# A change to a kernel

A Trainium2 kernel in raw Bass. Each change is traced through the code before it is run; then its result is given, and at the end why.

## The inputs

From the reference program:

~~~python
kernel_name = 'mk_seq_preln_d2_jaxref_r4_9aa738'
~~~

The reference program's inputs, by name, type and shape:

~~~text
L0_attn_x: float32 [4, 512, 512]
L0_attn_W_qkv: float32 [1536, 512]
L0_attn_W_o: float32 [512, 512]
L0_ffn_w1: float32 [1365, 512]
L0_ffn_w3: float32 [1365, 512]
L0_ffn_w2: float32 [512, 1365]
L1_attn_W_xproj: float32 [160, 512]
L1_attn_W_dt: float32 [512, 128]
L1_attn_b_dt: float32 [512]
L1_attn_A_log: float32 [512, 16]
L1_attn_D_param: float32 [512]
L1_ffn_ln1_w: float32 [512]
L1_ffn_ln2_w: float32 [512]
L1_ffn_kv_d_w: float32 [512, 128]
L1_ffn_q_d_w: float32 [512, 128]
L1_ffn_k_u_w: float32 [128, 256]
L1_ffn_v_u_w: float32 [128, 512]
L1_ffn_q_u_w: float32 [128, 256]
L1_ffn_rope_k_w: float32 [512, 256]
L1_ffn_rope_q_w: float32 [128, 256]
L1_ffn_o_w: float32 [512, 512]
L1_ffn_sh_gate: float32 [512, 256]
L1_ffn_sh_up: float32 [512, 256]
L1_ffn_sh_down: float32 [256, 512]
L1_ffn_r_gate: float32 [7, 512, 256]
L1_ffn_r_up: float32 [7, 512, 256]
L1_ffn_r_down: float32 [7, 256, 512]
L1_ffn_router_w: float32 [512, 7]
L1_ffn_router_b: float32 [7]
~~~

## The kernel

This version passes the check below. Parts that the changes do not touch are left out, as marked.

~~~python
from contextlib import ExitStack
import numpy as np
import concourse.bass as bass
from concourse import mybir
F32 = mybir.dt.float32
F32R = mybir.dt.float32r
BF16 = mybir.dt.bfloat16
U32 = mybir.dt.uint32
ALU = mybir.AluOpType
ACT = mybir.ActivationFunctionType
AX = mybir.AxisListType
P = 128
B, T, C = 4, 512, 512
NT = T // P
NK = C // P
NH, HD = 16, 32
RD = HD // 2
GH = 2
NG = NH // GH
HID = int(2 * C * 4 / 3)
NM = -(-HID // P)
NS = 16
RANK = 128
NR = 7
NE = NR + 1
EI = 256
ESIZE = 2 * NK * EI + 2 * C
TSIZE = 2 * NK * P + C
QKV = 3 * C
SCALE = HD ** -0.5
LN_EPS, RMS_EPS, HEAD_EPS = 1e-5, 1e-5, 1.1920929e-07
SCALING = 8.0
MASKED = -1e30
PACK = {}
_at = 0
for _name, _n in (("wo", NK * C), ("wx", NK * RANK), ("wbc", NK * 96), ("wdt", C), ("wkvd", NK * P),
                  ("wqd", NK * P), ("wq", C), ("wk", C // 2), ("wv", C), ("wkr", NK * C // 2),
                  ("wo1", NK * C), ("wr", NK * 8), ("ident", P), ("bdt", NK), ("dpar", NK),
                  ("alog", NK * NS), ("ln1", NK), ("ln2", NK), ("cos", NT * HD), ("sin", NT * HD),
                  ("cosd", NT * 2 * RD), ("sind", NT * 2 * RD), ("rb", 8), ("iota", 8)):
    PACK[_name] = (_at, _at + _n)
    _at += _n
NPACK = _at
NPACKB = 2 * NS * P + 3 * P
NU = NH * NT
def stack_of(h, j):
    r = NT + 2 * h + j
    return divmod(r, NT) if r < NG * NT else None
def d_transposes():
    for i in range(NT):
        yield ("stack", 1, 0, i), ("dve", "act")[i % 2]
    for u in range(NU + 2):
        h, i = divmod(u, NT)
        if u < NU and i % 2 and stack_of(h, i // 2):
            g, t = stack_of(h, i // 2)
            yield ("stack", 1, g, t), ("dve", "act")[t % 2]
        if u >= 2:
            yield ("p", u - 2), ("dve", "act")[(u - 2) % NT >= 2]
T_USES = ([(("norm", 0, i), "act") for i in range(NT)]
# ... lines 60 to 68 left out
T_INDEX = {key: n for n, (key, _) in enumerate(T_USES)}
T_ENGINE = dict(T_USES)
T_COUNT = {key: sum(e == eng for _, e in T_USES[:n + 1]) for n, (key, eng) in enumerate(T_USES)}
# ... lines 72 to 77 left out
def build(nc, x_in, pack_in, packb_in, wqkv_in, tern_in, exp_in, tern_q, out):
    KB = 1024
    base = 16512
    offs = {}
    def region(name, size):
        nonlocal base
        offs[name] = base
        base += size
    def at(name, shape, dtype, reg, off=0):
        return nc.alloc_sbuf_tensor_at(name, shape, dtype, offset=offs[reg] + off)
# ... lines 88 to 96 left out
    pack = at("pack", [P, NPACK], F32, "pack")
    packb = at("packb", [P, NPACKB], BF16, "packb")
    ring = at("ring", [P, 3, ESIZE], F32, "ring")
    tern = at("tern", [P, 3, TSIZE], F32R, "tern")
    X = at("X", [P, NT, C], F32, "keep")
    ACC = at("ACC", [P, NT, C], F32, "keep", 8 * KB)
    XET = at("XET", [P, NK, T], F32, "keep", 16 * KB)
    XN = at("XN", [P, 2, C], F32, "keep", 24 * KB)
    V1 = at("V1", [P, NT, NH, 33], F32, "v1")
    so = [0]
    def small(name, shape, dtype=F32):
        t = at(name, shape, dtype, "small", so[0])
        so[0] += -(-int(np.prod(shape[1:])) * 4 // 32) * 32
        assert so[0] <= 4 * KB
        return t
    ST6 = small("ST6", [P, NT, 6])
    MV = small("MV", [P, NT, 2])
    RS = small("RS", [P, NT, 4])
    HALF = small("HALF", [P, 32])
    SS = small("SS", [P, NT, 32])
    RN = small("RN", [P, NT, 32])
    DN = small("DN", [P, 2, NT])
    NMX = small("NMX", [P, 4])
    AN = small("AN", [P, NK * NS])
    SABS = small("SABS", [P, 3])
    THR = small("THR", [P, 8])
    PR = small("PR", [P, NT, 8])
    V8 = small("V8", [P, NT, 8])
    I8 = small("I8", [P, NT, 8], U32)
    IF8 = small("IF8", [P, NT, 8])
    RT = small("RT", [P, NT, 8])
    RT2 = small("RT2", [P, NT, 8])
    RSUM = small("RSUM", [P, NT])
    W8 = small("W8", [P, NT, 8])
    ONES = at("ONES", [P, P], F32, "keep", 24 * KB)
    XNT = at("XNT", [P, NK, T], F32, "arena", 16 * KB)
    QN = at("QN", [P, NT, 32, HD], F32, "arena")
    QKS = at("QKS", [P, 2, 2 * GH, T], F32R, "arena", 24 * KB)
    STK = at("STK", [P, 4, 2 * GH, 4, HD], F32R, "arena", 40 * KB)
    PT = at("PT", [P, 2, 1280], F32, "arena", 48 * KB)
    AO = (at("AOA", [P, NT, C], F32, "arena", 58 * KB), at("AOD", [P, NT, C], F32, "tern"))
    AOT = at("AOT", [P, NK, T], F32, "arena", 16 * KB)
    M1 = at("M1", [P, 32, HD], F32, "arena", 48 * KB)
    M2 = at("M2", [P, 32, HD], F32, "arena", 52 * KB)
    SQ = at("SQ", [P, 32, HD], F32, "arena", 56 * KB)
    KVD = at("KVD", [P, T], F32, "tern", 8 * KB)
    QD = at("QD", [P, T], F32, "tern", 10 * KB)
    PD = at("PD", [P, 3, T], F32, "arena", 48 * KB)
    PTD = at("PTD", [P, 3, T], F32, "arena", 54 * KB)
    XNH = at("XNH", [P, NK, T], F32R, "arena")
    XNL = at("XNL", [P, NK, T], F32R, "arena", 8 * KB)
    BTH = at("BTH", [P, 2, T], F32, "arena", 16 * KB)
    BG1 = at("BG1", [P, 2, T], F32, "arena", 20 * KB)
    BG = at("BG", [P, 2, T], F32, "arena", 24 * KB)
    BGH = at("BGH", [P, 2, T], F32R, "arena", 28 * KB)
    BGL = at("BGL", [P, 2, T], F32R, "arena", 32 * KB)
    DL = at("DL", [P, NK, T], F32, "arena")
    U = at("U", [P, NK, T], F32, "arena", 8 * KB)
    DA = at("DA", [P, 2, 2, T], F32, "arena", 24 * KB)
    HS = at("HS", [P, 2, 2, T], F32, "arena", 32 * KB)
    Y = at("Y", [P, NK, T], F32, "arena", 40 * KB)
    DR = at("DR", [P, T], F32, "arena", 48 * KB)
    HC = at("HC", [P, 2, 2, T], F32, "tern")
    R1 = at("R1", [96, T], F32, "tern", 8 * KB)
    BCS = at("BCS", [96, T], BF16, "tern", 10 * KB)
    BROW = at("BROW", [P, 2, T], F32, "tern", 12 * KB)
    GE = at("GE", [P, 2, 2, T], F32, "arena", 50 * KB)
    ETH = at("ETH", [P, 2, T], F32, "arena", 58 * KB)
    EG1 = at("EG1", [P, 2, T], F32, "arena", 62 * KB)
    WT = at("WT", [P, NM, TSIZE], F32, "arena")
    TQ = at("TQ", [P, 2, TSIZE], F32R, "keep")
    TG = at("TG", [P, 2, TSIZE], F32, "keep", 12 * KB)
    assert offs["arena"] + 66 * KB <= 229344, offs["arena"]
    def cst(name):
        a, b = PACK[name]
        return pack[:, a:b]
    wo = cst("wo").rearrange("p (k n) -> p k n", k=NK)
    wo1 = cst("wo1").rearrange("p (k n) -> p k n", k=NK)
    wx = cst("wx").rearrange("p (k n) -> p k n", k=NK)
    wbc = cst("wbc").rearrange("p (k n) -> p k n", k=NK)
    wdt = cst("wdt")
    wkvd = cst("wkvd").rearrange("p (k n) -> p k n", k=NK)
    wqd = cst("wqd").rearrange("p (k n) -> p k n", k=NK)
    wq, wk, wv = cst("wq"), cst("wk"), cst("wv")
    wkr = cst("wkr").rearrange("p (k n) -> p k n", k=NK)
    wr = cst("wr").rearrange("p (k n) -> p k n", k=NK)
    ident = cst("ident")
# ... lines 184 to 194 left out
    A_PLACE = {0: (0, 0), 1: (1, 512), 3: (1, 896), 2: (2, 1024)}
    A_UNIT = [(0, 0, 512), (1, 512, 512), (2, 1024, 256)]
    with ExitStack() as ctx:
        ps = ctx.enter_context(nc.psum_tensor("ps", [P, 8, 512], F32))
        sems = []
        def sem(name):
            s = ctx.enter_context(nc.semaphore(name))
            sems.append(s.num)
            return s
        x_loaded = sem("x_loaded")
        const_loaded = sem("const_loaded")
        wqkv_loaded = sem("wqkv_loaded")
        tern_loaded = [sem(f"tern_loaded{j}") for j in range(3)]
        exp_loaded = [sem(f"exp_loaded{j}") for j in range(3)]
        next_loaded = sem("next_loaded")
        stored = sem("stored")
        quant_stored = [sem("quant_stored0"), sem("quant_stored1")]
        init_done = sem("init_done")
        abs_sums = sem("abs_sums")
        abs_total = sem("abs_total")
        thr_ready = sem("thr_ready")
        quant_gt = sem("quant_gt")
        quant_ready = sem("quant_ready")
        an_exp = sem("an_exp")
        x_added = sem("x_added")
        n_stats = sem("n_stats")
        n_aggr = sem("n_aggr")
        n_rstd = sem("n_rstd")
        n_xn = sem("n_xn")
        n_hi = sem("n_hi")
        y_base = sem("y_base")
        pool_step = sem("pool_step")
        t_full = sem("t_full")
        t_free = {"act": sem("t_free_act"), "dve": sem("t_free_dve")}
# ... lines 229 to 295 left out
        HIGH = (slice(0, 2), slice(0, 4, 2))
        LOW = (slice(2, 4), slice(1, 4, 2))
        def stack_parts(g, i, z):
            st = STK[:, i].rearrange("p (s h) a d -> p s h a d", s=2)[:, z]
            qn = QN[:, i].rearrange("p (s h) (o d) -> p s h o d", s=2, o=1)[:, z, GH * g:GH * (g + 1)]
            return st, qn.to_broadcast([P, GH, 2, HD])
        def tile(i):
            return slice(i * P, (i + 1) * P)
        def t_bank(pe, key):
            if T_BEFORE[key]:
                t_emptied(pe, T_BEFORE[key])
            return T_BANK[key]
        def t_emptied(eng, key):
            eng.wait_ge(t_free[T_ENGINE[key]], T_COUNT[key])
        def pe_norm(pe, k, i):
            pe.wait_ge(n_xn, 4 * k + i + 1)
            bank = t_bank(pe, ("norm", k, i))
            for j in range(NK):
                last = pe.transpose(ps[:, bank, tile(j)], XN[:, i % 2, tile(j)], ident)
            last.then_inc(t_full, 1)
        def pe_stack(pe, s, g, i):
            pe.wait_ge(stack_ready, 2 * (NG * NT * s + NT * g + i + 1))
            bank = t_bank(pe, ("stack", s, g, i))
            for j in range(2 * GH):
                last = pe.transpose(ps[:, bank, tile(j)],
                                    STK[:, i, j].rearrange("p a d -> p (a d)").bitcast(F32),
                                    ident)
            last.then_inc(t_full, 1)
        def pe_project(pe, s, w):
            for i in range(NT):
                pe.wait_ge(a_head if s == 0 else d_head, NH)
                bank = t_bank(pe, ("heads", s, i))
                for j in range(NK):
                    last = pe.transpose(ps[:, bank, tile(j)], AO[s][:, i, tile(j)], ident)
                last.then_inc(t_full, 1)
                if i > 0:
                    pe_project_tile(pe, s, w, i - 1)
            pe_project_tile(pe, s, w, NT - 1)
        def pe_project_tile(pe, s, w, i):
            t_emptied(pe, ("heads", s, i))
            for k in range(NK):
                last = pe.matmul(ps[:, 2 + i], AOT[:, k, tile(i)], w[:, k], start=(k == 0), stop=(k == NK - 1))
            last.then_inc(proj_done, 1)
        def pe_A(pe, experts):
# ... lines 340 to 378 left out
                        w = T - kt * P
                        pe.matmul(ps[:, 2 + u % 4, off:off + w], QKS[:, g % 2, GH + hh, tile(kt)],
                                  QKS[:, g % 2, hh, kt * P:T], start=True, stop=False, skip_group_check=True)
                        last = pe.matmul(ps[:, 2 + u % 4, off:off + P], identb, mask_t, start=False, stop=True,
                                         skip_group_check=True)
                    last.then_inc(a_scores, 1)
                for j in range(2):
                    if stack_of(h, j):
                        pe_stack(pe, 0, *stack_of(h, j))
                if h:
                    pe_A_pv(pe, h - 1)
            pe_A_pv(pe, NH - 1)
            pe_project(pe, 0, wo)
        def pe_A_pv(pe, h):
            pe.wait_ge(a_exp, 3 * (h + 1))
            if h >= 2:
                pe.wait_ge(a_head, h - 1)
            for i in range(NT):
                for kt in range(i + 1):
                    col = A_PLACE[kt][1] + (i - kt) * P
                    last = pe.matmul(ps[:, 6 + h % 2, 33 * i:33 * i + 33], PT[:, h % 2, col:col + P],
                                     V1[:, kt, h], start=(kt == 0), stop=(kt == i))
            last.then_inc(a_pv, 1)
        def e_slot(e):
            return (e + 2) % 3
        def h_bank(m):
            return 2 * (1 - m % 2)
        def pe_B(pe, experts):
# ... lines 407 to 417 left out
            def up(m):
                pe.wait_ge(tern_loaded[m % 3], 16 * (m // 3 + 1))
                if m == 0:
                    t_emptied(pe, ("norm", 1, NT - 1))
# ... lines 422 to 430 left out
            def down(m):
                pe.wait_ge(b_hi, m + 1)
                pe.wait_ge(b_lo, m + 1)
                if m == 0 and experts:
                    pe.wait_ge(e_acc, 2 * NT)
                for i in range(NT):
                    for a in range(2):
                        last = pe.matmul(ps[:, 4 + i], (BGH, BGL)[a][:, m % 2, tile(i)],
                                         tern[:, m % 3, 2 * NK * P:TSIZE],
                                         start=(m + a == 0), stop=(m == NM - 1 and a == 1),
                                         skip_group_check=True)
                last.then_inc(b_down, 1)
# ... lines 443 to 447 left out
        def z_bank(j):
            return (0, 1, 6, 7)[j]
        def pe_C_prep(pe, experts):
            if experts:
                pe.wait_ge(b_g, NM)
                pe_E_up(pe, 2, 0)
            for i in range(2):
# ... lines 455 to 470 left out
            for j in range(NK):
                if j == NK - 1:
                    pe.wait_ge(c_split, 2)
                pe.matmul(ps[:, z_bank(j)], wdt[:, tile(j)], DR[:], start=True, stop=True).then_inc(c_z, 1)
            if experts:
                for i in range(NT):
                    pe_E_down(pe, 2, i)
        def pe_C_rows(pe, n):
            if n == 0:
                pe.wait_ge(c_split, 6)
                pe.wait_ge(c_relu, NK)
                pe.wait_ge(c_abs, NK)
            if n >= 2:
                pe.wait_ge(c_bu[0], n - 1)
                pe.wait_ge(c_bu[1], n - 1)
                pe.wait_ge(c_hc, 2 * (n - 1))
            pe.matmul(ps[:, 6 * (1 - n % 2)], sel[:, n], BCS[:], start=True, stop=True).then_inc(c_rowB, 1)
            pe.matmul(ps[:, 6 * (1 - n % 2) + 1], sel[:, NS + n], BCS[:], start=True, stop=True).then_inc(c_rowC, 1)
        def pe_C_out(pe, experts):
            e = NE - 1
# ... lines 491 to 507 left out
        def pe_D(pe, experts):
# ... lines 509 to 516 left out
            for i in range(NT):
# ... lines 518 to 527 left out
                last.then_inc(qk_done, 1)
                pe.matmul(ps[:, b0 + 2], KVD[:, tile(i)], wv, start=True, stop=True).then_inc(v_done, 1)
            pe.wait_ge(v_copied, 2 * NT)
            pe.wait_ge(rope_parts, 6 * NT)
# ... lines 532 to 534 left out
            for u in range(NU + 4):
                if u < NU:
# ... lines 537 to 546 left out
                    pe.matmul(ps[:, bank, tile(i)], identb, mask_q, start=False, stop=True,
                              skip_group_check=True).then_inc(d_scores, 1)
                    if i % 2 and stack_of(h, i // 2):
                        pe_stack(pe, 1, *stack_of(h, i // 2))
# ... lines 551 to 568 left out
            for i in range(NT):
                pe_norm(pe, 4, i)
        def copy_p(eng, copy, v):
            key = ("p", v)
            eng.wait_ge(t_full, T_INDEX[key] + 1)
            if v >= 3:
                eng.wait_ge(d_pv, v - 2)
            n = (v % NT + 1) * P
            copy(PTD[:, v % 3, 0:n], ps[:, T_BANK[key], 0:n]).then_inc(t_free[T_ENGINE[key]], 1)
        def e_banks(e):
            return (6, 7, 6, 7) if e < 2 else (2, 3, 4, 5)
        def pe_logits(pe):
            for i in range(NT):
                for k in range(NK):
                    last = pe.matmul(ps[:, 5, 8 * i:8 * i + 8], XET[:, k, tile(i)], wr[:, k],
                                     start=(k == 0), stop=(k == NK - 1))
            last.then_inc(e_logit, 1)
        def pe_E_gate_up(pe, e, m, n):
            q = 2 * e + m
            if e:
                pe.wait_ge(exp_loaded[e_slot(e)], 16 * ((e + 2) // 3))
            if q:
                pe.wait_ge(e_ge if n else e_g1, q)
            for k in range(NK):
                c = (n * NK + k) * EI + m * P
                last = pe.matmul(ps[:, e_banks(e)[n]], ring[:, e_slot(e), c:c + P], XET[:, k],
                                 start=(k == 0), stop=(k == NK - 1))
            last.then_inc(e_up if n else e_gate, 1)
        def pe_E_up(pe, e, m):
            pe_E_gate_up(pe, e, m, 0)
            pe_E_gate_up(pe, e, m, 1)
        def pe_E_down(pe, e, i):
            d = NT * e + i
            pe.wait_ge(e_ge, 2 * e + 2)
            if d >= 2:
                pe.wait_ge(e_acc, d - 1)
            for m in range(2):
                c = 2 * NK * EI + m * C
                last = pe.matmul(ps[:, e_banks(e)[2 + d % 2]], GE[:, e % 2, m, tile(i)],
                                 ring[:, e_slot(e), c:c + C], start=(m == 0), stop=(m == 1))
            last.then_inc(e_down, 1)
# ... lines 610 to 635 left out
        def v_stats(v, k, i, src):
            v.bn_stats(ST6[:, i], src).then_inc(n_stats, 1)
            v.wait_ge(n_stats, 4 * k + i + 1)
            v.bn_aggr(MV[:, i], ST6[:, i]).then_inc(n_aggr, 1)
        def v_normalize(v, k, i):
# ... lines 641 to 647 left out
            if k == 4:
                v.tensor_scalar(XN[:, i % 2], ACC[:, i], RS[:, i, 1:2], None, ALU.mult).then_inc(n_xn, 1)
                v.wait_ge(n_xn, 4 * k + i + 1)
                v.tensor_tensor(ACC[:, i], ACC[:, i], X[:, i], ALU.add).then_inc(y_base, 1)
                return
            r = RS[:, i, 3:4] if k == 3 else RS[:, i, 1:2]
            v.tensor_scalar(XN[:, i % 2], X[:, i], MV[:, i, 0:1], r, ALU.subtract, ALU.mult).then_inc(n_xn, 1)
        def v_evac_scaled(v, k, i, dst, w):
            v.wait_ge(t_full, T_INDEX["norm", k, i] + 1)
            v.tensor_tensor(dst[:, :, tile(i)],
                            ps[:, T_BANK["norm", k, i]].rearrange("p (j t) -> p j t", j=NK),
                            w.rearrange("p (j t) -> p j t", t=1).to_broadcast([P, NK, P]),
                            ALU.mult).then_inc(t_free["dve"], 1)
        def evac_stack(eng, copy, s, g, i):
            key = ("stack", s, g, i)
            eng.wait_ge(t_full, T_INDEX[key] + 1)
            if g >= 2:
                if s == 0:
                    eng.wait_ge(a_scores, 3 * GH * (g - 1))
                else:
                    eng.wait_ge(d_scores, NT * GH * (g - 1))
            copy(QKS[:, g % 2, :, tile(i)],
                 ps[:, T_BANK[key]].rearrange("p (j t) -> p j t", j=2 * GH)).then_inc(t_free[T_ENGINE[key]], 1)
        def v_evac_stack(v, s, g, i):
            if T_ENGINE["stack", s, g, i] == "dve":
                evac_stack(v, v.tensor_copy, s, g, i)
        def v_head(v, s, h):
            if s == 0:
                v.wait_ge(a_pv, h + 1)
            else:
                v.wait_ge(d_pv, NT * (h + 1))
            o = ps[:, 6 + h % 2, 0:33 * NT].rearrange("p (i d) -> p i d", d=33)
            v.reciprocal(DN[:, h % 2], o[:, :, 32]).then_inc(recip_done, 1)
            v.wait_ge(recip_done, NH * s + h + 1)
            v.tensor_tensor(AO[s][:, :, h * HD:(h + 1) * HD], o[:, :, 0:HD],
                            DN[:, h % 2].rearrange("p (i d) -> p i d", d=1).to_broadcast([P, NT, HD]),
                            ALU.mult).then_inc(a_head if s == 0 else d_head, 1)
        def v_A(v, experts):
# ... lines 686 to 701 left out
            for i in range(NT + 1):
                if i < NT:
# ... lines 704 to 710 left out
                    for z in range(2):
                        v.tensor_tensor(M2[:, :, z::2], qk[:, :, 1 - z::2],
                                        sin_a[:, i:i + 1, z::2].to_broadcast([P, 32, HD // 2]),
                                        ALU.mult).then_inc(rope_parts, 1)
                    v.tensor_reduce(SS[:, i], SQ[:], AX.X, ALU.add).then_inc(ss_ready, 1)
                    v.wait_ge(rope_parts, 3 * (i + 1))
                    v.tensor_tensor(QN[:, i], M1[:], M2[:], ALU.add).then_inc(rope_done, 1)
                if i:
                    j = i - 1
# ... lines 720 to 733 left out
            for i in range(NT + 1):
                if i < NT:
                    v.wait_ge(proj_done, i + 1)
                    v.tensor_tensor(X[:, i], X[:, i], ps[:, 2 + i], ALU.add).then_inc(x_added, 1)
                    v.wait_ge(x_added, i + 1)
                    v_stats(v, 1, i, X[:, i])
                if i:
                    v_normalize(v, 1, i - 1)
        def v_B(v, experts):
            for i in range(NT):
# ... lines 744 to 746 left out
                v.tensor_tensor(XNL[:, :, tile(i)], ps[:, T_BANK[key]].rearrange("p (j t) -> p j t", j=NK),
                                XNH[:, :, tile(i)].bitcast(F32), ALU.subtract).then_inc(t_free["dve"], 1)
                if experts and i % 2:
                    v_E_gate(v, 2 + i // 2)
# ... lines 751 to 754 left out
            for m in range(NM + 1):
# ... lines 756 to 761 left out
                if m:
# ... lines 763 to 766 left out
                    v.tensor_tensor(BGL[:, j % 2], BG[:, j % 2], BGH[:, j % 2].bitcast(F32),
                                    ALU.subtract).then_inc(b_lo, 1)
                if m < NM:
                    v.wait_ge(b_h3, m + 1)
# ... lines 771 to 774 left out
                    v.tensor_tensor(BG[:, m % 2], BG1[:, m % 2], ps[:, h_bank(m) + 1], ALU.mult).then_inc(b_g, 1)
            v.wait_ge(b_down, NM)
            for i in range(NT + 1):
                if i < NT:
                    v.scalar_tensor_tensor(X[:, i], ps[:, 4 + i], THR[:, 7:8], X[:, i], ALU.mult,
                                           ALU.add).then_inc(x_added, 1)
                    v.wait_ge(x_added, NT + i + 1)
                    v_stats(v, 2, i, X[:, i])
# ... lines 783 to 787 left out
        def v_C_prep(v, experts):
# ... lines 789 to 791 left out
            v.wait_ge(c_split, 1)
            v.tensor_tensor(R1[:], rows, BCS[:], ALU.subtract).then_inc(c_split, 1)
            v.wait_ge(c_split, 2)
            for p0 in (32, 64):
# ... lines 796 to 815 left out
        def row(n, c):
            return ps[:, 6 * (1 - n % 2) + c:6 * (1 - n % 2) + c + 1, :].to_broadcast([P, 2, T])
        def C_in(eng, u):
            n, q = divmod(u, 2)
            eng.wait_ge(c_rowB_out, n + 1)
            if n == 0:
                eng.wait_ge(c_u, 1)
            if u >= 2:
                eng.wait_ge(c_hc, u - 1)
            b = BROW[:, n % 2:n % 2 + 1, :].to_broadcast([P, 2, T]) if q else row(n, 0)
            eng.tensor_tensor(HS[:, u % 2], U[:, 2 * q:2 * q + 2], b, ALU.mult).then_inc(c_bu[q], 1)
        def v_C_scan(v, u):
            n, q = divmod(u, 2)
            v.wait_ge(c_bu[q], n + 1)
            v.wait_ge(c_da, 2 * (u + 1))
            h = HS[:, u % 2].rearrange("p j t -> p (j t)")
            v.tensor_tensor_scan(h, DA[:, u % 2].rearrange("p j t -> p (j t)"), h, 0.0, ALU.mult,
                                 ALU.add).then_inc(c_scan, 1)
        def v_C_out(v, u):
            n, q = divmod(u, 2)
            v.wait_ge(c_rowC, n + 1)
            v.wait_ge(c_scan, u + 1)
            if u >= 2:
                v.wait_ge(c_y, u - 1)
            v.tensor_tensor(HC[:, u % 2], HS[:, u % 2], row(n, 1), ALU.mult).then_inc(c_hc, 1)
# ... lines 841 to 854 left out
        def v_E_gate(v, q):
            v.wait_ge(e_tanh, q + 1)
            if q >= 2:
                v.wait_ge(e_ge, q - 1)
            v.scalar_tensor_tensor(EG1[:, q % 2], ETH[:, q % 2], 1.0, ps[:, e_banks(q // 2)[0]],
                                   ALU.add, ALU.mult).then_inc(e_g1, 1)
        def v_E_up(v, q):
            e, m = divmod(q, 2)
            v.wait_ge(e_up, q + 1)
            v.wait_ge(e_g1, q + 1)
            if e >= 2:
                v.wait_ge(e_down, NT * (e - 1))
            v.tensor_tensor(GE[:, e % 2, m], EG1[:, q % 2], ps[:, e_banks(e)[1]], ALU.mult).then_inc(e_ge, 1)
        def v_E_acc(v, e, i):
            d = NT * e + i
            v.wait_ge(e_down, d + 1)
            if e:
                v.wait_ge(e_acc, d - NT + 1)
            w = W8[:, i, 7:8] if e == 0 else W8[:, i, e - 1:e]
            v.scalar_tensor_tensor(ACC[:, i], ps[:, e_banks(e)[2 + d % 2]], w, ACC[:, i], ALU.mult,
                                   ALU.add).then_inc(e_acc, 1)
        def v_scan(v, experts):
            steps = v_C_steps(v)
# ... lines 878 to 894 left out
        def v_experts(v):
            v_route(v)
            for e in range(NE):
                for m in range(2):
                    v_E_gate(v, 2 * e + m)
                    v_E_up(v, 2 * e + m)
                    if e > 2:
                        v_E_acc(v, e - 1, 2 * m)
                        v_E_acc(v, e - 1, 2 * m + 1)
                if e < 2 or e == NE - 1:
                    for i in range(NT):
                        v_E_acc(v, e, i)
        def v_C_end(v, experts):
# ... lines 908 to 911 left out
            for j in range(NK):
                v.wait_ge(c_y, 2 * NS - 1 + j // 2)
                v.scalar_tensor_tensor(Y[:, j], XNT[:, j], cst("dpar")[:, j:j + 1], Y[:, j], ALU.mult,
                                       ALU.add).then_inc(c_yt, 1)
            if experts:
                v_E_acc(v, e - 1, 2)
# ... lines 918 to 920 left out
            for i in range(NT + 1):
                if i < NT:
                    v.wait_ge(t_full, T_INDEX["y", i] + 1)
                    v.tensor_tensor(X[:, i], X[:, i], ps[:, T_BANK["y", i]], ALU.add).then_inc(t_free["dve"], 1)
                    t_emptied(v, ("y", i))
                    v_stats(v, 3, i, X[:, i])
# ... lines 927 to 936 left out
        def v_D(v, experts):
            for i in range(NT):
# ... lines 939 to 957 left out
                v.tensor_tensor(QN[:, i, :, RD:HD], M1[:, :, 0:RD], M2[:, :, 0:RD],
                                ALU.add).then_inc(qn_ready, 1)
            for i in range(NT):
                v_evac_stack(v, 1, 0, i)
            for u in range(NU + 4):
                h, i = divmod(u, NT)
                if u < NU:
# ... lines 965 to 967 left out
                    v.tensor_reduce(NMX[:, u % 4:u % 4 + 1], ps[:, 2 + u % 3, 0:(i + 1) * P], AX.X, ALU.max,
                                    negate=True).then_inc(d_max, 1)
                    if i % 2 and stack_of(h, i // 2):
                        v_evac_stack(v, 1, *stack_of(h, i // 2))
# ... lines 972 to 981 left out
            for i in range(NT + 1):
                if i < NT:
                    v.wait_ge(proj_done, NT + i + 1)
                    v.wait_ge(y_base, i + 1)
                    v.tensor_tensor(ACC[:, i], ACC[:, i], ps[:, 2 + i], ALU.add).then_inc(x_added, 1)
                    v.wait_ge(x_added, 2 * NT + i + 1)
                    v_stats(v, 4, i, ACC[:, i])
# ... lines 989 to 991 left out
        def v_route(v):
            step = [0]
            def link(ins):
                step[0] += 1
                ins.then_inc(e_step, 1)
                v.wait_ge(e_step, step[0])
            v.wait_ge(e_logit, 1)
            lg = ps[:, 5, 0:8 * NT].rearrange("p (i e) -> p i e", e=8)
            v.tensor_tensor(RT[:], lg, cst("rb").rearrange("p (o e) -> p o e", o=1).to_broadcast([P, NT, 8]),
                            ALU.add).then_inc(e_zb, 1)
            v.wait_ge(e_sig, 1)
            link(v.tensor_scalar(PR[:, :, 0:NR], RT2[:, :, 0:NR], 0.5, 0.5, ALU.mult, ALU.add))
# ... lines 1004 to 1021 left out
        def s_copy_bank(s, key, dst):
            s.wait_ge(t_full, T_INDEX[key] + 1)
            s.copy(dst, ps[:, T_BANK[key]].rearrange("p (j t) -> p j t", j=NK)).then_inc(t_free["act"], 1)
        def s_tanh(s, q):
            s.wait_ge(e_gate, q + 1)
            if q >= 2:
                s.wait_ge(e_g1, q - 1)
            s.activation(ETH[:, q % 2], ps[:, e_banks(q // 2)[0]], ACT.Tanh, scale=0.5).then_inc(e_tanh, 1)
        def s_route(s):
            s.wait_ge(e_zb, 1)
            s.activation(RT2[:], RT[:], ACT.Tanh, scale=0.5).then_inc(e_sig, 1)
# ... lines 1033 to 1066 left out
        def s_stack(s, g, i):
            if g == 0:
                s.wait_ge(qn_ready, i + 1)
            if g:
                s.wait_ge(t_full, T_INDEX["stack", 0, g - 1, i] + 1)
            for z in range(2):
                st, qn = stack_parts(g, i, z)
                s.copy(st[:, :, HIGH[z]], qn).then_inc(stack_hi, 1)
        def s_v(s, k, i):
            s.wait_ge(v_done, NT * k + i + 1)
            s.copy(V1[:, i, :, 0:HD], ps[:, 4 + 3 * (i % 2)].rearrange("p (h d) -> p h d", d=HD)).then_inc(v_copied, 1)
        def s_B(s, experts):
# ... lines 1079 to 1084 left out
            for m in range(NM):
                s.wait_ge(b_h1, m + 1)
                if m >= 2:
                    s.wait_ge(b_g1, m - 1)
                s.activation(BTH[:, m % 2], ps[:, h_bank(m)], ACT.Tanh, scale=THR[:, 6:7]).then_inc(b_tanh, 1)
                s.wait_ge(b_g, m + 1)
                if m >= 2:
# ... lines 1092 to 1109 left out
        def s_C_decay(s, u):
            n, q = divmod(u, 2)
            if u == 0:
                s.wait_ge(c_delta, 1)
                s.wait_ge(c_zero, 1)
            if u >= 2:
                s.wait_ge(c_scan, u - 1)
            for jj in range(2):
                j = 2 * q + jj
                s.activation(DA[:, u % 2, jj, 1:T], DL[:, j, 1:T], ACT.Exp,
                             scale=AN[:, j * NS + n:j * NS + n + 1]).then_inc(c_da, 1)
        def s_C_row(s, n):
            s.wait_ge(c_rowB, n + 1)
            if n >= 2:
                s.wait_ge(c_bu[1], n - 1)
            s.copy(BROW[:, n % 2], ps[:, 6 * (1 - n % 2)]).then_inc(c_rowB_out, 1)
# ... lines 1126 to 1138 left out
        def s_experts(s):
            s_route(s)
            for q in range(2 * NE):
                s_tanh(s, q)
# ... lines 1143 to 1174 left out
        def pool_steps(p):
            count = [0]
            def link(ins):
                count[0] += 1
                ins.then_inc(pool_step, 1)
                p.wait_ge(pool_step, count[0])
            return link
# ... lines 1182 to 1206 left out
        def p_stack(p, s, g, i):
# ... lines 1208 to 1218 left out
            for z in range(2):
                st, qn = stack_parts(g, i, z)
                p.tensor_tensor(st[:, :, LOW[z]], qn, st[:, :, HIGH[z]].bitcast(F32),
                                ALU.subtract).then_inc(stack_ready, 1)
        def p_A(p, link):
            for i in range(NT):
# ... lines 1225 to 1237 left out
        def p_C(p):
            C_in(p, 1)
            for u in range(2 * NS):
# ... lines 1241 to 1247 left out
                else:
                    p.wait_ge(c_y, u - 1)
                    p.tensor_tensor(y, y, HC[:, u % 2], ALU.add).then_inc(c_y, 1)
        def p_D(p, link):
            for i in range(NT):
                p_rstd(p, link, 3, i)
            for g in range(NG):
                for i in range(NT):
                    p_stack(p, 1, g, i)
            for i in range(NT):
                p_rstd(p, link, 4, i)
        def clear():
            nc.all_engine_barrier(sems_to_clear=range(min(sems), max(sems) + 1))
        def prologue():
            with nc.Block() as block:
                @block.sync
                def _(sp):
                    for m in range(NM):
                        sp.dma_start(WT[:, m], tern_in[m]).then_inc(tern_loaded[0], 16)
                    sp.dma_start(packb[:], packb_in).then_inc(const_loaded, 16)
                    sp.dma_start(pack[:], pack_in).then_inc(const_loaded, 16)
                    sp.dma_start(wqkv[:], wqkv_in.rearrange("p (k n) -> p k n", k=NK)).then_inc(wqkv_loaded, 16)
                    for m in range(NM):
                        sp.wait_ge(quant_ready, 3 * (m + 1))
                        sp.dma_start(tern_q[m], TQ[:, m % 2].bitcast(F32)).then_inc(quant_stored[m % 2], 16)
                    sp.wait_ge(quant_stored[0], 16 * ((NM + 1) // 2))
                    sp.wait_ge(quant_stored[1], 16 * (NM // 2))
                    sp.wait_ge(wqkv_loaded, 16)
                @block.gpsimd
                def _(p):
                    p.memset(HALF[:], -0.5)
                    p.memset(V1[:, :, :, HD:HD + 1], 1.0)
                    p.memset(PR[:, :, NR:8], -1.0)
                    p.memset(W8[:, :, NR:8], 1.0 / (2 * SCALING))
                @block.scalar
                def _(s):
                    s.wait_ge(const_loaded, 32)
                    s.activation(AN[:], cst("alog"), ACT.Exp).then_inc(an_exp, 1)
                @block.tensor
                def _(pe):
                    pe.wait_ge(abs_sums, 3)
                    pe.wait_ge(init_done, 1)
                    pe.matmul(ps[:, 2, 0:3], ONES[:], SABS[:], start=True, stop=True).then_inc(abs_total, 1)
                @block.vector
                def _(v):
                    v.memset(ONES[:], 1.0).then_inc(init_done, 1)
                    cols = (slice(0, NK * P), slice(NK * P, 2 * NK * P), slice(2 * NK * P, TSIZE))
                    v.wait_ge(tern_loaded[0], 16 * NM)
                    for n, c in enumerate(cols):
                        v.tensor_reduce(SABS[:, n:n + 1], WT[:, :, c], AX.XY, ALU.add,
                                        apply_absolute_value=True).then_inc(abs_sums, 1)
                    v.wait_ge(abs_total, 1)
                    mean = 1.0 / (HID * C)
                    v.tensor_scalar(THR[:, 0:3], ps[:, 2, 0:3], mean, 0.5, ALU.mult, ALU.mult).then_inc(thr_ready, 1)
                    v.wait_ge(thr_ready, 1)
                    v.tensor_scalar(THR[:, 3:6], THR[:, 0:3], -1.0, None, ALU.mult).then_inc(thr_ready, 1)
                    v.tensor_copy(THR[:, 6:7], THR[:, 0:1]).then_inc(thr_ready, 1)
                    v.scalar_tensor_tensor(THR[:, 7:8], THR[:, 0:1], 4.0, THR[:, 1:2], ALU.mult,
                                           ALU.mult).then_inc(thr_ready, 1)
                    v.wait_ge(thr_ready, 4)
                    v.tensor_tensor(THR[:, 7:8], THR[:, 7:8], THR[:, 2:3], ALU.mult).then_inc(thr_ready, 1)
                    for m in range(NM + 1):
                        if m < NM:
                            if m >= 2:
                                v.wait_ge(quant_ready, 3 * (m - 1))
                            for n, c in enumerate(cols):
                                v.tensor_scalar(TG[:, m % 2, c], WT[:, m, c], THR[:, 3 + n:4 + n], None,
                                                ALU.is_lt).then_inc(quant_gt, 1)
                        if m:
                            j = m - 1
                            v.wait_ge(quant_gt, 3 * m)
                            if j >= 2:
                                v.wait_ge(quant_stored[j % 2], 16 * (j // 2))
                            for n, c in enumerate(cols):
                                v.scalar_tensor_tensor(TQ[:, j % 2, c], WT[:, j, c], THR[:, n:n + 1],
                                                       TG[:, j % 2, c], ALU.is_gt,
                                                       ALU.subtract).then_inc(quant_ready, 1)
                    v.wait_ge(an_exp, 1)
                    v.tensor_scalar(AN[:], AN[:], -1.0, None, ALU.mult)
            clear()
        def load_tern(sp, m):
            if m >= 3:
                sp.wait_ge(b_down, m - 2)
            sp.dma_start(tern[:, m % 3].bitcast(F32), tern_q[m]).then_inc(tern_loaded[m % 3], 16)
        def load_expert(sp, e):
            if e >= 3:
                sp.wait_ge(e_down, NT * (e - 2))
            sp.dma_start(ring[:, e_slot(e)], exp_in[e]).then_inc(exp_loaded[e_slot(e)], 16)
        def step(x_batch, out_batch, experts):
            with nc.Block() as block:
                @block.sync
                def _(sp):
                    sp.dma_start(X[:], x_batch).then_inc(x_loaded, 16)
                    for m in range(3):
                        load_tern(sp, m)
                    if experts:
                        sp.wait_ge(v_done, NT)
                        for e in range(1, 4):
                            load_expert(sp, e)
                    for m in range(3, NM):
                        load_tern(sp, m)
                        if experts and m == 3:
                            load_expert(sp, 4)
                    if experts:
                        for e in range(5, NE):
                            load_expert(sp, e)
                        sp.wait_ge(e_acc, NT * NE)
                        sp.dma_start(out_batch, ACC[:]).then_inc(stored, 16)
                        sp.dma_start(wqkv[:], wqkv_in.rearrange("p (k n) -> p k n", k=NK)).then_inc(wqkv_loaded, 16)
                    sp.dma_start(ring[:, e_slot(0)], exp_in[0]).then_inc(next_loaded, 16)
                    sp.wait_ge(next_loaded, 16)
                    if experts:
                        sp.wait_ge(stored, 16)
                        sp.wait_ge(wqkv_loaded, 16)
                @block.tensor
                def _(pe):
                    pe_A(pe, experts)
                    pe_B(pe, experts)
                    pe_C_prep(pe, experts)
                    pe_scan(pe, experts)
                    pe_C_out(pe, experts)
                    pe_D(pe, experts)
                @block.vector
                def _(v):
                    v_A(v, experts)
                    v_B(v, experts)
                    v_C_prep(v, experts)
                    v_scan(v, experts)
                    v_C_end(v, experts)
                    v_D(v, experts)
                @block.scalar
                def _(s):
                    s_A(s, experts)
                    s_B(s, experts)
                    s_C_prep(s, experts)
                    s_scan(s, experts)
                    s_D(s)
                @block.gpsimd
                def _(p):
                    link = pool_steps(p)
                    p_A(p, link)
                    for i in range(NT):
                        p_rstd(p, link, 2, i)
                    p.wait_ge(b_down, NM)
                    p.memset(DA[:, :, :, 0:1], 0.0).then_inc(c_zero, 1)
                    p_C(p)
                    p_D(p, link)
# ... lines 1395 to 1398 left out
                def _(sp):
                    for e in range(1, NE):
                        load_expert(sp, e)
                    sp.wait_ge(e_acc, NT * NE)
                    sp.dma_start(out_rows[B - 1], ACC[:]).then_inc(stored, 16)
                    sp.wait_ge(stored, 16)
                @block.tensor
                def _(pe):
                    pe_experts(pe)
                @block.vector
                def _(v):
                    v_experts(v)
                @block.scalar
                def _(s):
                    s_experts(s)
# ... lines 1414 to 1419 left out
def channel_blocks(w):
    return w.reshape(-1, P, w.shape[1]).transpose(1, 0, 2).reshape(P, -1)
def kernel(**inputs):
# ... lines 1423 to 1426 left out
    def table(width, repeat):
        inv = (1.0 / 10000.0 ** (np.arange(0, width, 2, dtype=np.float32) / np.float32(width))).astype(np.float32)
        f = np.arange(T, dtype=np.float32)[:, None] * inv[None, :]
        f = np.repeat(f, 2, -1) if repeat else np.concatenate([f, f], -1)
        return np.cos(f).astype(np.float32), np.sin(f).astype(np.float32)
    def tokens(t):
        return t.reshape(NT, P, -1).transpose(1, 0, 2).reshape(P, -1)
# ... lines 1434 to 1443 left out
    cols = {
        "wo": channel_blocks(a["L0_attn_W_o"].T), "wx": channel_blocks(wxp[:RANK].T),
        "wbc": channel_blocks(np.concatenate([wxp[RANK:].T] * 3, 1)), "wdt": a["L1_attn_W_dt"].T,
        "wkvd": channel_blocks(a["L1_ffn_kv_d_w"]), "wqd": channel_blocks(a["L1_ffn_q_d_w"]),
        "wq": np.concatenate([a["L1_ffn_q_u_w"], a["L1_ffn_rope_q_w"]], 1), "wk": a["L1_ffn_k_u_w"],
        "wv": a["L1_ffn_v_u_w"], "wkr": channel_blocks(a["L1_ffn_rope_k_w"]),
# ... lines 1450 to 1456 left out
    pack = np.zeros((P, NPACK), np.float32)
    for name, (lo, hi) in PACK.items():
        pack[:, lo:hi] = cols[name]
    packb = np.zeros((P, NPACKB), np.float32)
# ... lines 1461 to 1467 left out
    packb = packb.astype(ml_dtypes.bfloat16)
# ... lines 1469 to 1476 left out
    experts = np.zeros((NE, P, ESIZE), np.float32)
# ... lines 1478 to 1480 left out
        experts[e] = np.concatenate([channel_blocks(g), channel_blocks(u), channel_blocks(d)], 1)
# ... lines 1482 to 1486 left out
    aps = [nc.dram_tensor(k + "_dram", v.shape, mybir.dt.from_np(v.dtype), kind="ExternalInput").ap()
           for k, v in arrays.items()]
    tern_q = nc.dram_tensor("tern_q", (NM, P, TSIZE), F32, kind="Internal").ap()
    out = nc.dram_tensor("out_dram", (B * T, C), F32, kind="ExternalOutput").ap()
# ... lines 1491 to 1494 left out
~~~

## The check

Each version is built for the chip and then run in the instruction-level simulator with its race detector on. The run must end, and the outputs must be finite and agree with the reference within bounds. A version can fail by a data race, a semaphore race, a deadlock, NaN or inf, wrong values, a read of memory that it has not written, or a refusal by the build. The simulator fills memory that was never written with NaN and refuses most reads of bytes that still belong to an earlier tile.

## Change 1, to the kernel above

~~~diff
--- before.py
+++ after.py
@@ -41,6 +41,7 @@
     PACK[_name] = (_at, _at + _n)
     _at += _n
 NPACK = _at
+NLATE = PACK["ident"][0]
 NPACKB = 2 * NS * P + 3 * P
 NU = NH * NT
 def stack_of(h, j):
@@ -118,6 +119,7 @@
     DN = small("DN", [P, 2, NT])
     NMX = small("NMX", [P, 4])
     AN = small("AN", [P, NK * NS])
+    SPART = small("SPART", [P, 3, NM])
     SABS = small("SABS", [P, 3])
     THR = small("THR", [P, 8])
     PR = small("PR", [P, NT, 8])
@@ -164,8 +166,8 @@
     ETH = at("ETH", [P, 2, T], F32, "arena", 58 * KB)
     EG1 = at("EG1", [P, 2, T], F32, "arena", 62 * KB)
     WT = at("WT", [P, NM, TSIZE], F32, "arena")
-    TQ = at("TQ", [P, 2, TSIZE], F32R, "keep")
-    TG = at("TG", [P, 2, TSIZE], F32, "keep", 12 * KB)
+    WQ = at("WQ", [P, NM, TSIZE], F32R, "arena")
+    TG = at("TG", [P, 3, TSIZE], F32, "ring", 2 * ESIZE * 4)
     assert offs["arena"] + 66 * KB <= 229344, offs["arena"]
     def cst(name):
         a, b = PACK[name]
@@ -208,12 +210,15 @@
         exp_loaded = [sem(f"exp_loaded{j}") for j in range(3)]
         next_loaded = sem("next_loaded")
         stored = sem("stored")
-        quant_stored = [sem("quant_stored0"), sem("quant_stored1")]
+        quant_stored = sem("quant_stored")
+        late_loaded = sem("late_loaded")
         init_done = sem("init_done")
+        chunk_loaded = [sem(f"chunk_loaded{m}") for m in range(NM)]
+        abs_parts = sem("abs_parts")
         abs_sums = sem("abs_sums")
         abs_total = sem("abs_total")
         thr_ready = sem("thr_ready")
-        quant_gt = sem("quant_gt")
+        quant_lt = [sem("quant_lt_pool"), sem("quant_lt_dve")]
         quant_ready = sem("quant_ready")
         an_exp = sem("an_exp")
         x_added = sem("x_added")
@@ -388,6 +393,8 @@
                 if h:
                     pe_A_pv(pe, h - 1)
             pe_A_pv(pe, NH - 1)
+            if not experts:
+                pe.wait_ge(late_loaded, 16)
             pe_project(pe, 0, wo)
         def pe_A_pv(pe, h):
             pe.wait_ge(a_exp, 3 * (h + 1))
@@ -1259,43 +1266,54 @@
         def clear():
             nc.all_engine_barrier(sems_to_clear=range(min(sems), max(sems) + 1))
         def prologue():
+            cols = (slice(0, NK * P), slice(NK * P, 2 * NK * P), slice(2 * NK * P, TSIZE))
             with nc.Block() as block:
                 @block.sync
                 def _(sp):
                     for m in range(NM):
-                        sp.dma_start(WT[:, m], tern_in[m]).then_inc(tern_loaded[0], 16)
-                    sp.dma_start(packb[:], packb_in).then_inc(const_loaded, 16)
-                    sp.dma_start(pack[:], pack_in).then_inc(const_loaded, 16)
+                        sp.dma_start(WT[:, m], tern_in[m]).then_inc(chunk_loaded[m], 16)
+                    sp.dma_start(pack[:, NLATE:], pack_in[:, NLATE:]).then_inc(const_loaded, 16)
+                    sp.dma_start(packb[:], packb_in).then_inc(wqkv_loaded, 16)
                     sp.dma_start(wqkv[:], wqkv_in.rearrange("p (k n) -> p k n", k=NK)).then_inc(wqkv_loaded, 16)
                     for m in range(NM):
                         sp.wait_ge(quant_ready, 3 * (m + 1))
-                        sp.dma_start(tern_q[m], TQ[:, m % 2].bitcast(F32)).then_inc(quant_stored[m % 2], 16)
-                    sp.wait_ge(quant_stored[0], 16 * ((NM + 1) // 2))
-                    sp.wait_ge(quant_stored[1], 16 * (NM // 2))
-                    sp.wait_ge(wqkv_loaded, 16)
+                        sp.dma_start(tern_q[m], WQ[:, m].bitcast(F32)).then_inc(quant_stored, 16)
+                    sp.wait_ge(quant_stored, 16 * NM)
+                    sp.wait_ge(wqkv_loaded, 32)
+                def below(eng, m):
+                    if m >= 3:
+                        eng.wait_ge(quant_ready, 3 * (m - 2))
+                    for n, c in enumerate(cols):
+                        eng.tensor_scalar(TG[:, m % 3, c], WT[:, m, c], THR[:, 3 + n:4 + n], None,
+                                          ALU.is_lt).then_inc(quant_lt[m % 2], 1)
                 @block.gpsimd
                 def _(p):
                     p.memset(HALF[:], -0.5)
                     p.memset(V1[:, :, :, HD:HD + 1], 1.0)
                     p.memset(PR[:, :, NR:8], -1.0)
                     p.memset(W8[:, :, NR:8], 1.0 / (2 * SCALING))
+                    p.wait_ge(thr_ready, 2)
+                    for m in range(0, NM, 2):
+                        below(p, m)
                 @block.scalar
                 def _(s):
-                    s.wait_ge(const_loaded, 32)
+                    s.wait_ge(const_loaded, 16)
                     s.activation(AN[:], cst("alog"), ACT.Exp).then_inc(an_exp, 1)
                 @block.tensor
                 def _(pe):
-                    pe.wait_ge(abs_sums, 3)
+                    pe.wait_ge(abs_sums, 1)
                     pe.wait_ge(init_done, 1)
                     pe.matmul(ps[:, 2, 0:3], ONES[:], SABS[:], start=True, stop=True).then_inc(abs_total, 1)
                 @block.vector
                 def _(v):
                     v.memset(ONES[:], 1.0).then_inc(init_done, 1)
-                    cols = (slice(0, NK * P), slice(NK * P, 2 * NK * P), slice(2 * NK * P, TSIZE))
-                    v.wait_ge(tern_loaded[0], 16 * NM)
-                    for n, c in enumerate(cols):
-                        v.tensor_reduce(SABS[:, n:n + 1], WT[:, :, c], AX.XY, ALU.add,
-                                        apply_absolute_value=True).then_inc(abs_sums, 1)
+                    for m in range(NM):
+                        v.wait_ge(chunk_loaded[m], 16)
+                        for n, c in enumerate(cols):
+                            v.tensor_reduce(SPART[:, n, m:m + 1], WT[:, m, c], AX.X, ALU.add,
+                                            apply_absolute_value=True).then_inc(abs_parts, 1)
+                    v.wait_ge(abs_parts, 3 * NM)
+                    v.tensor_reduce(SABS[:], SPART[:], AX.X, ALU.add).then_inc(abs_sums, 1)
                     v.wait_ge(abs_total, 1)
                     mean = 1.0 / (HID * C)
                     v.tensor_scalar(THR[:, 0:3], ps[:, 2, 0:3], mean, 0.5, ALU.mult, ALU.mult).then_inc(thr_ready, 1)
@@ -1306,22 +1324,15 @@
                                            ALU.mult).then_inc(thr_ready, 1)
                     v.wait_ge(thr_ready, 4)
                     v.tensor_tensor(THR[:, 7:8], THR[:, 7:8], THR[:, 2:3], ALU.mult).then_inc(thr_ready, 1)
-                    for m in range(NM + 1):
-                        if m < NM:
-                            if m >= 2:
-                                v.wait_ge(quant_ready, 3 * (m - 1))
-                            for n, c in enumerate(cols):
-                                v.tensor_scalar(TG[:, m % 2, c], WT[:, m, c], THR[:, 3 + n:4 + n], None,
-                                                ALU.is_lt).then_inc(quant_gt, 1)
-                        if m:
-                            j = m - 1
-                            v.wait_ge(quant_gt, 3 * m)
-                            if j >= 2:
-                                v.wait_ge(quant_stored[j % 2], 16 * (j // 2))
-                            for n, c in enumerate(cols):
-                                v.scalar_tensor_tensor(TQ[:, j % 2, c], WT[:, j, c], THR[:, n:n + 1],
-                                                       TG[:, j % 2, c], ALU.is_gt,
-                                                       ALU.subtract).then_inc(quant_ready, 1)
+                    below(v, 1)
+                    for m in range(NM):
+                        v.wait_ge(quant_lt[m % 2], 3 * (m // 2 + 1))
+                        for n, c in enumerate(cols):
+                            v.scalar_tensor_tensor(WQ[:, m, c], WT[:, m, c], THR[:, n:n + 1],
+                                                   TG[:, m % 3, c], ALU.is_gt,
+                                                   ALU.subtract).then_inc(quant_ready, 1)
+                        if m % 2 == 0 and m + 3 < NM:
+                            below(v, m + 3)
                     v.wait_ge(an_exp, 1)
                     v.tensor_scalar(AN[:], AN[:], -1.0, None, ALU.mult)
             clear()
@@ -1338,6 +1349,8 @@
                 @block.sync
                 def _(sp):
                     sp.dma_start(X[:], x_batch).then_inc(x_loaded, 16)
+                    if not experts:
+                        sp.dma_start(pack[:, :NLATE], pack_in[:, :NLATE]).then_inc(late_loaded, 16)
                     for m in range(3):
                         load_tern(sp, m)
                     if experts:
~~~

### Trace

1. Hunks in order.
 - `NLATE = PACK["ident"][0]` splits `pack`.
 - `SPART` [P,3,NM] enters the small region.
 - `TQ` is replaced by `WQ`, over `WT` in the arena. `TG` gets three slots and moves to "ring" at `2 * ESIZE * 4`.
 - Semaphores: one `quant_stored`, plus `late_loaded`, 11 `chunk_loaded`, `abs_parts`, and two `quant_lt` in place of `quant_gt`.
 - `pe_A` gains a wait on `late_loaded`.
 - The prologue loads per chunk, reduces per chunk, shares the `is_lt` pass between GpSimd and VectorE, and writes in place.
 - A step without experts loads `pack[:, :NLATE]`.

2. Constants. HID = int(1365.33) = 1365, so NM = 11. TSIZE = 1024 + 512 = 1536, or 6144 bytes. ESIZE = 2048 + 1024 = 3072, or 12288 bytes. `WT` and `WQ` take 11 * 6144 = 67584 bytes, exactly the asserted 66 KB of arena.

3. Small region, in bytes. ST6 96, MV 32, RS 64, HALF 128, SS 512, RN 512, DN 32, NMX 32 and AN 256 make 1664. SPART has 33 elements, 132 bytes, rounded to 160, giving 1824. SABS and THR give 1888, the six 128-byte arrays 2656, RSUM 2688, W8 2816. The assertion at 4096 holds.

4. Where does `TG` land? It starts at ring + 24576 and runs 18432 bytes, to 43008. The ring tensor is 3 * 12288 = 36864 bytes, so the last 6144 bytes lie past it. The region list is left out. The order of the `at` calls is pack, packb, ring, tern, keep, which suggests the spill falls on `tern` (18432 bytes). In the printed prologue nothing touches `tern`: its loads begin in `step`, behind `clear()`. Were "keep" next, the live tensor there is `ONES` at 24 KB, clear of a 6144-byte spill.

5. Can the `wqkv` load, in flight during the prologue, hit `TG`? The placement of `wqkv` is left out. Its size is 4 * 1536 * 4 = 24576 bytes, exactly two ring slots. Experts 1 and onward wait for `v_done` before loading slots 0 and 1, and `wqkv` is reloaded after the last expert. That fits `wqkv` at ring offset 0, ending where `TG` begins. No printed line shows an overlap; this remains an inference.

6. Loads and partial sums. Chunk m raises its own `chunk_loaded[m]` by 16 and VectorE waits 16 before its three reduces, so no increment can stand in for another. `SPART[:, n, m:m+1]` is written for every n, m: 33 increments, and `v.wait_ge(abs_parts, 3 * NM)` asks 33. The reduce of [P,3,11] over X gives [P,3] into `SABS`. PE waits `abs_sums` 1 and `init_done` 1. The sums equal the former XY sums apart from fp32 rounding.

7. Thresholds on GpSimd. `p.wait_ge(thr_ready, 2)`: increment 1 is `THR[:, 0:3]`, and VectorE waits for it. Increment 2 is `THR[:, 3:6]`; the `THR[:, 6:7]` copy comes third. The Trainium skill states that the VectorE queue is strict FIFO, so 2 means columns 3 to 5 are written. GpSimd reads only those. The later write of `THR[:, 7:8]` is to other bytes.
 Does GpSimd know that `WT` has landed? It waits on no `chunk_loaded`. VectorE waited on all eleven, then came the reduces, `abs_parts`, `abs_sums`, the matmul, `abs_total` and `thr_ready`. The chain is complete.

8. Quantisation by hand. GpSimd `below(0)` fills slot 0 and `below(2)` slot 2, without waits. VectorE `below(1)` fills slot 1.
 - m=0: wait `quant_lt[0]` >= 3, three writes, `quant_ready` 3; then `below(3)` waits 3 and refills slot 0.
 - m=1: wait `quant_lt[1]` >= 3; `quant_ready` 6. GpSimd `below(4)` waits 3*(4-2) = 6 and refills slot 1, which chunk 1 has released.
 - m=2: wait `quant_lt[0]` >= 6; `quant_ready` 9; `below(5)` waits 9 for slot 2.
 - m=6: `below(9)` waits 21, chunks 0 to 6 done.
 - m=8: m+3 = 11 is not below 11, so nothing is added.
 - m=10: GpSimd `below(10)` waited 24, chunks 0 to 7; VectorE waits `quant_lt[0]` >= 18, from 6 * 3 increments.
 Odd chunks 1, 3, 5, 7, 9 give 15, and m=9 asks 15. Every chunk is compared once.

9. Deadlock? `below(m)` needs chunk m-3 finished, while VectorE at chunk k needs only `below(k)`. Each dependence points to a lower chunk, and VectorE issues `below(m+3)` after the writes of m. There is no cycle.

10. Semaphore ambiguity? `quant_lt[0]` is raised by GpSimd alone, `quant_lt[1]` by VectorE alone, and `quant_ready` by VectorE alone. At m=1 the increments of `below(3)` are already queued, but they follow those of `below(1)` on one FIFO. GpSimd's six instructions per pair of chunks touch the same partitions per core, so no core reads another's output.

11. The in-place write. `WQ[:, m, c]` covers the bytes of `WT[:, m, c]`. Another reader of those bytes is `below(m)`; the `quant_lt` wait orders it first. Input and output address match element by element, and two SBUF tensor inputs exclude the two-port modes. All operands start at partition 0. An F32R output was already used with `TQ`, and the store bitcasts to F32.

12. Removed waits. The old `quant_stored[j % 2]` wait guarded reuse of two `TQ` slots; `WQ` has eleven and reuses none. All eleven stores are awaited together: 176 = 16 * 11, a full total, so mixed partial counts do no harm. The arena is rewritten only after `clear()`. The old const wait of 32 covered packb; packb and `wqkv` now share `wqkv_loaded`, awaited at 32 by SP before the barrier. Scalar waits `const_loaded` 16, which covers `alog`, as `alog` lies behind `ident`.

13. The late half. NLATE sums the sizes from wo to wr, 8864 columns: projection weights and the router matrix. In the printed lines only TensorE reads those. The first printed use is `pe_project(pe, 0, wo)`, directly behind `pe.wait_ge(late_loaded, 16)`; wx, wdt, wkvd and the rest follow on the same queue. `pe_logits` uses `wr` with the experts, hence later. VectorE and ScalarE use ln1, ln2, cos, sin, bdt, dpar and rb, all behind `ident` and loaded in the prologue. The left-out parts of `pe_A` and the step loop hide whether the first step has `experts` false; the code with no previous batch implies it, as the expert phase works on an earlier `ACC`.

14. Is the operand legal on GpSimd? `tensor_scalar` with a [P,1] fp32 SBUF scalar and `is_lt`, SBUF to SBUF, touches no PSUM. The Trainium skill does not say that GpSimd lacks the comparison; the limit it gives is PSUM access. Net semaphores rise by 13, against the 256 on the core, of which some are reserved.

15. Weighing. The riskiest new access is `TG` at ring + 24576 with its 6144-byte spill; the printed prologue has no other writer in slot 2 or `tern`, and `clear()` closes it against later loads. Next is the in-place `WQ`, closed by `v.wait_ge(quant_lt[m % 2], 3 * (m // 2 + 1))`. No fault follows from the printed lines, so the forecast is a pass, with the hidden region list as the main doubt.

Verdict before the run: it passes the check (chance of passing: 86 in 100).

### Result

The version passed the check.

## Why change 1 passed

A near version deadlocked:

~~~text
DeadlockException: Deadlock detected!
simulate(): machine quiescent with 29 timeline(s) still parked — deadlock:
  core 0 I-135: parked on SemWait { wait: SyncWait { sync_type: semaphore, id: 131, ant_name: Some("quant_ready"), wait_mode: sem_ge_imm, wait_value: Some(3), wait_reg: None }, receive_overhead_ns: 0 }
  core 0 I-172: parked on SemWait { wait: SyncWait { sync_type: semaphore, id: 131, ant_name: Some("quant_ready"), wait_mode: sem_ge_imm, wait_value: Some(6), wait_reg: None }, receive_overhead_ns: 35 }
[cut]
~~~

From that version to this one:

~~~diff
--- before.py
+++ after.py
@@ -1327,6 +1327,4 @@
                     below(v, 1)
                     for m in range(NM):
-                        if m % 2 == 0 and m + 3 < NM:
-                            below(v, m + 3)
                         v.wait_ge(quant_lt[m % 2], 3 * (m // 2 + 1))
                         for n, c in enumerate(cols):
@@ -1334,4 +1332,6 @@
                                                    TG[:, m % 3, c], ALU.is_gt,
                                                    ALU.subtract).then_inc(quant_ready, 1)
+                        if m % 2 == 0 and m + 3 < NM:
+                            below(v, m + 3)
                     v.wait_ge(an_exp, 1)
                     v.tensor_scalar(AN[:], AN[:], -1.0, None, ALU.mult)
~~~

The place where it could most easily break is the spot where VectorE refills a `TG` slot. `below(v, m + 3)` opens with `eng.wait_ge(quant_ready, 3 * (m - 2))`, which for chunk 3 asks 3. Only VectorE's own `scalar_tensor_tensor` writes raise `quant_ready`, three per chunk. Here `if m % 2 == 0 and m + 3 < NM:` stands after those writes, so at m=0 the count is headed for 3 by instructions issued ahead of the wait.

The near version put the same two lines ahead of the writes. VectorE then waits for 3 from increments that stand behind it in its own in-order stream, so the count stays 0. The message fits: one instruction is parked on `quant_ready` >= 3 and one on >= 6. The 6 is GpSimd's `below(4)`, 3 * (4 - 2). The message names no engine, and two waits ask 3: `sp.wait_ge(quant_ready, 3 * (m + 1))` at m=0 and VectorE's `below(3)`. The sync block is written before the gpsimd block and the vector block after it, so if the instruction numbers follow that order, I-135, below I-172, is SP's wait, and VectorE's own line is among those cut. The rule comes from the code: an engine must issue the increments before its own wait for them.

The GpSimd half needs no such order, since VectorE raises its counts. The in-place `WQ` write is held behind its `is_lt` reads by `v.wait_ge(quant_lt[m % 2], 3 * (m // 2 + 1))`.

On a chip. No chip run of this version is shown, and a pass in the simulator leaves that open.

The trace in hindsight. The forecast was right. Steps 8 and 9 decided it: "VectorE issues `below(m+3)` after the writes of m" is exactly the line order that the near version reverses.

Step 10 is false in "GpSimd's six instructions per pair of chunks". `for m in range(0, NM, 2)` gives GpSimd one chunk of each pair, and `below` issues one `tensor_scalar` for each of three column ranges, so the number is three. Its conclusion stands.

Step 4 rested on the left-out region list, step 5 on the left-out placement of `wqkv`, and step 13 partly on the left-out parts of `pe_A` and the step loop. In the simulator, the pass settles that `TG` at ring + 24576 with its 6144-byte spill harmed nothing, and that `late_loaded` came before the reads of the late columns.

To carry over. When one engine both refills a rotating buffer and raises the semaphore that frees its slots, check that each refill's wait is issued after the instructions that raise the count it asks for.
